# A change to a kernel

A Trainium2 kernel in Tile for eight cores. Each change is traced through the code before it is run; then its result is given, and at the end why.

## The inputs

From the reference program:

~~~python
kernel_name = 'mk_macaron_d1_jaxref_r8_71a774'
~~~

The reference program's inputs, by name, type and shape, before any split over the cores:

~~~text
L0_attn_x: bfloat16 [2, 2048, 256]
L0_attn_conv_w: bfloat16 [3, 256, 192]
L0_attn_conv_b: bfloat16 [192]
L0_attn_wq: bfloat16 [64, 8, 64]
L0_attn_bq: bfloat16 [8, 64]
L0_attn_wk: bfloat16 [64, 8, 64]
L0_attn_bk: bfloat16 [8, 64]
L0_attn_wv: bfloat16 [64, 8, 64]
L0_attn_bv: bfloat16 [8, 64]
L0_attn_wo: bfloat16 [8, 64, 64]
L0_attn_bo: bfloat16 [64]
L0_attn_proj_w: bfloat16 [64, 256]
L0_attn_proj_b: bfloat16 [256]
L0_ffn_gate_up_proj: bfloat16 [8, 352, 256]
L0_ffn_down_proj: bfloat16 [8, 256, 176]
L0_ffn_router_w: bfloat16 [8, 256]
~~~

## The kernel

This version passes the check below.

~~~python
import numpy as np
import concourse.bass as bass
import concourse.tile as tile
from concourse import mybir
BF = mybir.dt.bfloat16
FH = mybir.dt.float16
F32 = mybir.dt.float32
ACTF = mybir.ActivationFunctionType
ALU = mybir.AluOpType
AX = mybir.AxisListType
GROUPS = [list(range(8))]
def input_shard_spec():
    return {"L0_attn_x": ("core_a", ("core_b", "hbm"), None)}
def kernel(tc, ins, outs):
    nc = tc.nc
    V, S, G, T, DS = nc.vector, nc.scalar, nc.gpsimd, nc.tensor, nc.sync
    ins = {k: v[tuple(slice(None) for _ in v.shape)] for k, v in ins.items()}
    x = ins["L0_attn_x"]
    out = outs[0][:, :, :]
    with tc.sbuf_pool(name="const", bufs=1) as cp, \
            tc.sbuf_pool(name="work", bufs=2) as wp, \
            tc.psum_pool(name="ps", bufs=1) as pp:
        def ps(shape, dt, *_):
            n = int(np.prod(shape[1:]))
            t = pp.tile([128, 512 if dt == F32 else 1024], dt, tag="r", bufs=8, name="ps")
            v = t[0:shape[0], 0:n]
            if len(shape) == 3:
                v = v.rearrange("p (a b) -> p a b", a=shape[1])
            elif len(shape) == 4:
                v = v.rearrange("p (a b c) -> p a b c", a=shape[1], b=shape[2])
            return v
        wz = cp.tile([128, 512], BF, name="wz")
        V.memset(wz[:], 0.0)
        def ident(dt, name):
            t = cp.tile([128, 128], dt, name=name)
            G.memset(t[:], 0.0)
            G.affine_select(out=t[:], in_=t[:], compare_op=ALU.not_equal, fill=1.0, base=0,
                            pattern=[[-1, 128]], channel_multiplier=1)
            return t
        idb = ident(BF, "idb")
        idh = ident(FH, "idh")
        tb = cp.tile([128, 1], F32, name="tb")
        V.memset(tb[:], 0.0)
        S.activation(out=tb[:], in_=tb[:], func=ACTF.Silu)
        mh = cp.tile([128, 2], F32, name="mh")
        V.memset(mh[:], -0.5)
        xv = x.rearrange("a (t p) d -> p (a t) d", p=128)
        xs = [None] * 4
        xh = []
        for half in (1, 0):
            t = cp.tile([128, 2, 256], BF, name="xs%d" % half)
            (DS if half else S).dma_start(out=t[:], in_=xv[:, half * 2:half * 2 + 2, :])
            xs[half * 2], xs[half * 2 + 1] = t[:, 0, :], t[:, 1, :]
        gsrc = ins["L0_ffn_gate_up_proj"].rearrange("e r d -> (e r d)").rearrange("(s p f) -> p s f", s=2, p=128)
        wn = []
        JC = [(0, 3), (3, 6), (6, 9), (9, 11)]
        def load_wn(c):
            a, b = JC[c]
            t = cp.tile([128, 2, (b - a) * 256], BF, name="wn%d" % c)
            (DS, S)[c % 2].dma_start(out=t[:], in_=gsrc[:, :, a * 256:b * 256])
            wn.append(t)
        load_wn(0)
        rwn = cp.tile([8, 256], BF, name="rwn")
        S.dma_start(out=rwn[:], in_=ins["L0_ffn_router_w"])
        load_wn(1)
        wqkv = cp.tile([64, 3, 512], BF, name="wqkv")
        won = cp.tile([128, 4, 64], BF, name="won")
        pw = cp.tile([64, 256], BF, name="pw")
        for i, n in enumerate(("wq", "wk", "wv")):
            DS.dma_start(out=wqkv[:, i, :], in_=ins["L0_attn_" + n].rearrange("d h k -> d (h k)"))
        load_wn(2)
        load_wn(3)
        S.dma_start(out=won[:], in_=ins["L0_attn_wo"].rearrange("h k o -> (h k) o").rearrange("(c p) o -> p c o", p=128))
        S.dma_start(out=pw[:], in_=ins["L0_attn_proj_w"])
        dn = []
        for dt in range(2):
            t = cp.tile([128, 8, 176], BF, name="dn%d" % dt)
            DS.dma_start(out=t[:], in_=ins["L0_ffn_down_proj"][:, dt * 128:(dt + 1) * 128, :].rearrange("e p h -> p e h"))
            dn.append(t[:].rearrange("p e h -> p (e h)"))
        cw = cp.tile([128, 3, 2, 192], BF, name="cw")
        for t in range(3):
            DS.dma_start(out=cw[:, t, :, :],
                         in_=ins["L0_attn_conv_w"][t, :, :].rearrange("(k p) c -> p k c", p=128))
        bqv = cp.tile([128, 2, 4], BF, name="bqv")
        cb = cp.tile([128, 2], BF, name="cb")
        bo = cp.tile([64, 1], BF, name="bo")
        pbn = cp.tile([1, 256], BF, name="pbn")
        with nc.allow_non_contiguous_dma(reason="small bias columns"):
            DS.dma_start(out=bqv[:, 0, :], in_=ins["L0_attn_bq"].rearrange("h k -> (h k)").rearrange("(c p) -> p c", p=128))
            DS.dma_start(out=bqv[:, 1, :], in_=ins["L0_attn_bv"].rearrange("h k -> (h k)").rearrange("(c p) -> p c", p=128))
            cbs = ins["L0_attn_conv_b"]
            DS.dma_start(out=cb[0:64, 0:1], in_=cbs[64:128].unsqueeze(1))
            DS.dma_start(out=cb[64:128, 0:1], in_=cbs[64:128].unsqueeze(1))
            DS.dma_start(out=cb[0:64, 1:2], in_=cbs[0:64].unsqueeze(1))
            DS.dma_start(out=cb[64:128, 1:2], in_=cbs[128:192].unsqueeze(1))
            DS.dma_start(out=bo[:], in_=ins["L0_attn_bo"].unsqueeze(1))
            DS.dma_start(out=pbn[:], in_=ins["L0_attn_proj_b"].unsqueeze(0))
        pid = DS.partition_id()
        selt = np.zeros((8, 8), np.float32)
        for r in range(8):
            if r % 4:
                selt[r, r - 1] = 1.0
        seld = nc.inline_tensor(selt, name="halo_sel")
        hsel = cp.tile([128, 8], F32, name="hsel")
        DS.dma_start(out=hsel[:], in_=seld[bass.ds(pid, 1), :].partition_broadcast(128))
        pwm = ps([128, 512], F32, "t", 2)
        for i in range(6):
            T.matmul(pwm[:], lhsT=wz[:, 0:128], rhs=wz[:], start=True, stop=True)
        def ln_stats(src, tag):
            n = len(src)
            st = wp.tile([128, n, 6], F32, tag="st" + tag, name="st", bufs=4)
            mv = wp.tile([128, n, 2], F32, tag="mv" + tag, name="mv", bufs=4)
            for t in range(n):
                V.bn_stats(out=st[:, t, :], in_=src[t])
                V.bn_aggr(out=mv[:, t, :], in_=st[:, t, :])
            rs = wp.tile([128, n], F32, tag="rs" + tag, name="rs", bufs=4)
            ve = wp.tile([128, n], F32, tag="ve" + tag, name="ve", bufs=4)
            G.tensor_scalar(out=ve[:], in0=mv[:, :, 1], scalar1=1e-5, scalar2=None, op0=ALU.add)
            G.tensor_tensor(out=rs[:], in0=ve[:], in1=mh[:, 0:n], op=ALU.pow)
            return mv, rs
        def norm(src, mv, rs, t, tag):
            h = wp.tile([128, 256], FH, tag="h" + tag, name="h", bufs=4)
            V.tensor_scalar(out=h[:], in0=src, scalar1=mv[:, t, 0:1], scalar2=rs[:, t:t + 1],
                            op0=ALU.subtract, op1=ALU.mult)
            return h
        def transpose_h(h):
            pt = ps([128, 2, 128], FH, "t", 2)
            for k in range(2):
                T.transpose(pt[:, k, :], h[:, k * 128:(k + 1) * 128], idh[:])
            return pt
        h1T = [cp.tile([128, 2, 128], FH, name="h1T%d" % i) for i in range(4)]
        xT = cp.tile([128, 2, 512], BF, name="xT")
        lnx = [None, None]
        def ln_x(half):
            lnx[half] = ln_stats([xs[half * 2], xs[half * 2 + 1]], "a%d" % half)
            yield
            h = [norm(xs[half * 2 + c], lnx[half][0], lnx[half][1], c, "a") for c in (1, 0)]
            yield
            for c in (1, 0):
                pt = transpose_h(h[1 - c])
                S.copy(out=h1T[half * 2 + c][:], in_=pt[:])
                yield
        selT = cp.tile([8, 8, 16], FH, name="selT")
        G.memset(selT[:], 0.0)
        G.affine_select(out=selT[:], in_=selT[:], compare_op=ALU.not_equal, fill=1.0, base=0,
                        pattern=[[-1, 8], [0, 16]], channel_multiplier=1)
        onesb = cp.tile([128, 128], BF, name="onesb")
        V.memset(onesb[:], 1.0)
        wT = [cp.tile([128, 2, 2, 128], BF, name="wT%d" % j) for j in range(11)]
        dT = [cp.tile([128, min(4, 11 - j), 256], BF, name="dT%d" % j) for j in (0, 4, 8)]
        def wt_transpose(j):
            pt = ps([128, 2, 2, 128], BF, "t", 2)
            w = wn[j // 3]
            o = (j % 3) * 256
            for k in range(2):
                for s in range(2):
                    T.transpose(pt[:, k, s, :], w[:, s, o + k * 128:o + (k + 1) * 128], idb[:])
            src = pt[:].rearrange("p k s (e g q) -> p g (k s e) q", g=2, q=16)
            dst = wT[j][:].rearrange("p g k (e q) -> p g (k e) q", q=16)
            if j % 2:
                S.copy(out=dst, in_=src)
            else:
                V.tensor_copy(out=dst, in_=src)
        def dn_transpose(i):
            n = min(4, 11 - i * 4)
            pt = ps([128, n, 2, 128], BF, "t", 2)
            for jj in range(n):
                for dt in range(2):
                    T.transpose(pt[:, jj, dt, :], dn[dt][:, bass.DynSlice(i * 4 + jj, 128, 11)], idb[:])
            (S.copy if i % 2 else V.tensor_copy)(
                out=dT[i][:].rearrange("p j d -> p (j d)"), in_=pt[:].rearrange("p j t d -> p (j t d)"))
        def router(lg, n, tag, res):
            m8 = wp.tile([128, n, 8], F32, tag="m8" + tag, name="m8")
            for t in range(n):
                V.max(out=m8[:, t, :], in_=lg[:, t, :])
            df = wp.tile([128, n], F32, tag="df" + tag, name="df")
            V.tensor_tensor(out=df[:], in0=m8[:, :, 0], in1=m8[:, :, 1], op=ALU.subtract)
            th = wp.tile([128, n], F32, tag="th" + tag, name="th")
            S.activation(out=th[:], in_=df[:], func=ACTF.Tanh, scale=0.5)
            hi = wp.tile([128, n], F32, tag="hi" + tag, name="hi")
            V.tensor_scalar(out=hi[:], in0=th[:], scalar1=0.5, scalar2=None, op0=ALU.mult)
            lo = wp.tile([128, n], F32, tag="lo" + tag, name="lo")
            V.tensor_scalar(out=lo[:], in0=th[:], scalar1=-0.25, scalar2=0.25, op0=ALU.mult, op1=ALU.add)
            bc = lambda a: a.unsqueeze(2).broadcast_to([128, n, 8])
            g1 = wp.tile([128, n, 8], F32, tag="g1" + tag, name="g1")
            V.tensor_tensor(out=g1[:], in0=lg[:], in1=bc(m8[:, :, 0]), op=ALU.is_ge)
            g2 = wp.tile([128, n, 8], F32, tag="g2" + tag, name="g2")
            V.tensor_tensor(out=g2[:], in0=lg[:], in1=bc(m8[:, :, 1]), op=ALU.is_ge)
            V.tensor_tensor(out=g1[:], in0=g1[:], in1=bc(hi[:]), op=ALU.mult)
            V.tensor_tensor(out=g1[:], in0=g1[:], in1=bc(lo[:]), op=ALU.add)
            cwt = wp.tile([128, n, 8], FH, tag="cwt" + tag, name="cwt")
            V.tensor_tensor(out=cwt[:], in0=g1[:], in1=g2[:], op=ALU.mult)
            yield
            pt = ps([8, n, 128], FH, "t", 2)
            for t in range(n):
                T.transpose(pt[:, t, :], cwt[:, t, :], idh[:])
            cT = wp.tile([8, n * 128], FH, tag="cT" + tag, name="cT")
            V.tensor_copy(out=cT[:], in_=pt[:].rearrange("e t p -> e (t p)"))
            yield
            px = ps([128, n * 128], F32, "t", 2)
            T.matmul(px[:], lhsT=selT[:].rearrange("e a b -> e (a b)"), rhs=cT[:], start=True, stop=True)
            cwx = wp.tile([128, n * 128], FH, tag="cwx" + tag, name="cwx")
            S.copy(out=cwx[:], in_=px[:])
            res.append(cwx)
        JG = [(0, 4), (4, 8), (8, 11)]
        def gate_up(hT, su, silus):
            for gi, (j0, j1) in enumerate(JG):
                n = j1 - j0
                pg = ps([128, n, 128], F32)
                pu = ps([128, n, 128], F32)
                for pt, g in ((pg, 0), (pu, 1)):
                    for j in range(j0, j1):
                        for k in range(2):
                            T.matmul(pt[:, j - j0, :], lhsT=wT[j][:, g, k, :], rhs=hT[:, k, :],
                                     start=(k == 0), stop=(k == 1))
                sg = wp.tile([128, 4, 128], FH, tag="sg", name="sg", bufs=4)
                silus.append(S.activation(out=sg[:, 0:n, :], in_=pg[:], func=ACTF.Silu))
                t = wp.tile([128, 4, 128], FH, tag="su%d" % gi, name="su", bufs=4)
                V.tensor_tensor(out=t[:, 0:n, :], in0=sg[:, 0:n, :], in1=pu[:], op=ALU.mult)
                su.append(t)
                yield
        def combine(su, cwx):
            act = []
            for gi, (j0, j1) in enumerate(JG):
                n = j1 - j0
                a = wp.tile([128, 4, 128], FH, tag="act%d" % gi, name="act", bufs=3)
                (G if gi == 0 else V).tensor_tensor(out=a[:, 0:n, :], in0=su[gi][:, 0:n, :],
                                                    in1=cwx.unsqueeze(1).broadcast_to([128, n, 128]), op=ALU.mult)
                act.append(a)
            return act
        def down(act):
            pd = ps([128, 256], F32)
            for j in range(11):
                T.matmul(pd[:], lhsT=act[j // 4][:, j % 4, :], rhs=dT[j // 4][:, j % 4, :],
                         start=(j == 0), stop=(j == 10))
            return pd
        rwT = cp.tile([128, 2, 8], BF, name="rwT")
        def first_router():
            pt = ps([128, 2, 8], BF, "t", 2)
            for k in range(2):
                T.transpose(pt[:, k, :], rwn[:, k * 128:(k + 1) * 128], idb[0:8, 0:8])
            V.tensor_copy(out=rwT[:], in_=pt[:])
            for k in range(2):
                pt = ps([128, 512], BF, "t", 2)
                for t in range(4):
                    T.transpose(pt[:, t * 128:(t + 1) * 128], xs[t][:, k * 128:(k + 1) * 128], idb[:])
                S.copy(out=xT[:, k, :], in_=pt[:])
            yield
            pl = ps([128, 5, 8], F32, "t", 2)
            for k in range(2):
                T.matmul(pl[:, 4, :], lhsT=onesb[:], rhs=rwT[:, k, :], start=(k == 0), stop=(k == 1))
            for t in range(4):
                for k in range(2):
                    T.matmul(pl[:, t, :], lhsT=xT[:, k, t * 128:(t + 1) * 128], rhs=rwT[:, k, :],
                             start=(k == 0), stop=(k == 1))
            csw = cp.tile([128, 8], F32, name="csw")
            V.tensor_copy(out=csw[:], in_=pl[:, 4, :])
            lg = wp.tile([128, 4, 8], F32, name="lg")
            for hh in range(2):
                sl = slice(hh * 2, hh * 2 + 2)
                mv, rs = lnx[hh]
                V.tensor_tensor(out=lg[:, sl, :], in0=mv[:, :, 0:1].broadcast_to([128, 2, 8]),
                                in1=csw[:].unsqueeze(1).broadcast_to([128, 2, 8]), op=ALU.mult)
                V.tensor_tensor(out=lg[:, sl, :], in0=pl[:, sl, :], in1=lg[:, sl, :], op=ALU.subtract)
                V.tensor_tensor(out=lg[:, sl, :], in0=lg[:, sl, :], in1=rs[:].unsqueeze(2).broadcast_to([128, 2, 8]), op=ALU.mult)
            yield
            yield from router(lg, 4, "a", cwx1)
            yield
        wqT = cp.tile([128, 4, 128], BF, name="wqT")
        wkT = cp.tile([128, 4, 2, 64], BF, name="wkT")
        wvT = cp.tile([128, 4, 2, 64], BF, name="wvT")
        am = cp.tile([128, 4, 128], FH, name="am")
        ub = cp.tile([128, 4], F32, name="ub")
        wop = cp.tile([128, 4, 256], FH, name="wop")
        bm = cp.tile([128, 4, 256], FH, name="bm")
        cst = cp.tile([128, 256], F32, name="cst")
        cbf = cp.tile([128, 2], F32, name="cbf")
        cwa = cp.tile([128, 3, 2, 2, 2, 64], BF, name="cwa")
        kbd = [cp.tile([128, 2, 128], FH, name="kbd%d" % b) for b in range(4)]
        vb = [cp.tile([128, 65], FH, name="vb%d" % b) for b in range(4)]
        mq = cp.tile([128, 128], BF, name="mq")
        ms = cp.tile([128, 128], BF, name="ms")
        def attn_consts():
            for t in (wqT, wkT, wvT):
                G.memset(t[:], 0.0)
            for b in range(4):
                G.memset(kbd[b][:], 0.0)
                G.memset(vb[b][:, 64:65], 1.0)
            G.memset(mq[:], 0.0)
            G.affine_select(out=mq[:], in_=mq[:], compare_op=ALU.is_ge, fill=-1e9, base=0,
                            pattern=[[-1, 128]], channel_multiplier=1)
            G.memset(ms[:], 0.0)
            G.affine_select(out=ms[:], in_=ms[:], compare_op=ALU.is_ge, fill=-1e9, base=0,
                            pattern=[[1, 128]], channel_multiplier=-1)
        def attn_fold():
            for i, dst in ((0, wqT), (1, wkT), (2, wvT)):
                pt = ps([128, 4, 64], BF, "t", 2)
                for c in range(4):
                    T.transpose(pt[:, c, :], wqkv[:, i, c * 128:(c + 1) * 128], idb[0:64, 0:64])
                if i == 0:
                    V.tensor_copy(out=dst[:, :, 0:64], in_=pt[:])
                else:
                    V.tensor_copy(out=dst[0:64, :, 0, :], in_=pt[0:64, :, :])
                    V.tensor_copy(out=dst[64:128, :, 1, :], in_=pt[64:128, :, :])
                yield
            pt = ps([64, 4, 128], BF, "t", 2)
            for c in range(4):
                T.transpose(pt[:, c, :], won[:, c, :], idb[:])
            woT = cp.tile([64, 4, 128], BF, name="woT")
            S.copy(out=woT[:], in_=pt[:])
            yield
            pa = ps([128, 4, 128], F32, "t", 2)
            for c in range(4):
                T.matmul(pa[:, c, :], lhsT=wqT[:, c, :], rhs=wkT[:, c, :, :].rearrange("p a b -> p (a b)"),
                         start=True, stop=True)
            S.activation(out=am[:], in_=pa[:], func=ACTF.Copy, scale=0.125)
            yield
            for hh in range(2):
                pt = ps([128, 2, 256], F32, "t", 2)
                for c in range(2):
                    T.matmul(pt[:, c, :], lhsT=woT[:, hh * 2 + c, :], rhs=pw[:], start=True, stop=True)
                S.copy(out=wop[:, hh * 2:hh * 2 + 2, :], in_=pt[:])
            yield
            for hh in range(2):
                pt = ps([128, 2, 256], F32, "t", 2)
                for c in range(2):
                    T.matmul(pt[:, c, :], lhsT=wvT[:, hh * 2 + c, :, :].rearrange("p a b -> p (a b)"),
                             rhs=wop[:, hh * 2 + c, :], start=True, stop=True)
                S.copy(out=bm[:, hh * 2:hh * 2 + 2, :], in_=pt[:])
            yield
            pu_ = ps([128, 4], F32, "t", 2)
            for c in range(4):
                T.matmul(pu_[:, c:c + 1], lhsT=wkT[:, c, :, :].rearrange("p a b -> p (a b)"), rhs=bqv[:, 0, c:c + 1],
                         start=True, stop=True)
            V.tensor_scalar(out=ub[:], in0=pu_[:], scalar1=0.125, scalar2=None, op0=ALU.mult)
            yield
            pc = ps([128, 256], F32, "t", 2)
            for c in range(4):
                T.matmul(pc[:], lhsT=bqv[:, 1, c:c + 1].broadcast_to([128, 128]), rhs=wop[:, c, :],
                         start=(c == 0), stop=False)
            T.matmul(pc[:], lhsT=bo[:].broadcast_to([64, 128]), rhs=pw[:], start=False, stop=False)
            T.matmul(pc[:], lhsT=onesb[0:1, :], rhs=pbn[:], start=False, stop=True)
            S.copy(out=cst[:], in_=pc[:])
            G.tensor_copy(out=cbf[:], in_=cb[:])
            G.tensor_copy(out=cwa[:, :, :, 0, 0, :], in_=cw[:, :, :, 64:128])
            G.tensor_copy(out=cwa[:, :, :, 0, 1, :], in_=cw[:, :, :, 64:128])
            G.tensor_copy(out=cwa[:, :, :, 1, 0, :], in_=cw[:, :, :, 0:64])
            G.tensor_copy(out=cwa[:, :, :, 1, 1, :], in_=cw[:, :, :, 128:192])
            yield
        x1 = [cp.tile([128, 256], F32, name="x1_%d" % b) for b in range(4)]
        xr = [cp.tile([128, 256], F32, name="xr_%d" % b) for b in range(4)]
        x2 = [cp.tile([128, 256], F32, name="x2_%d" % b) for b in range(4)]
        h2T = [cp.tile([128, 2, 130], FH, name="h2T%d" % b) for b in range(4)]
        h3T = [cp.tile([128, 2, 128], FH, name="h3T%d" % b) for b in range(4)]
        ob = [cp.tile([128, 256], BF, name="ob%d" % b) for b in range(4)]
        hall = cp.tile([128, 8, 4], FH, name="hall")
        hm = cp.tile([128, 4], FH, name="hm")
        oall = [cp.tile([128, 8, 256], BF, name="oall%d" % b) for b in range(4)]
        sil1, sil2, cwx1 = [], [], []
        def ffn1(b, after_down=None):
            su = []
            yield from gate_up(h1T[b], su, sil1)
            act = combine(su, cwx1[0][:, b * 128:(b + 1) * 128])
            yield
            pd = down(act)
            V.tensor_tensor(out=x1[b][:], in0=pd[:], in1=xs[b], op=ALU.add)
            G.tensor_tensor(out=xr[b][:], in0=x1[b][:], in1=cst[:], op=ALU.add)
            mv, rs = ln_stats([x1[b][:]], "b")
            yield
            h = norm(x1[b][:], mv, rs, 0, "b")
            yield
            pt = transpose_h(h)
            S.copy(out=h2T[b][:, :, 2:130], in_=pt[:])
            if b == 3:
                V.tensor_copy(out=hm[:].rearrange("p (k t) -> p k t", k=2), in_=pt[:, :, 126:128])
            else:
                V.tensor_copy(out=h2T[b + 1][:, :, 0:2], in_=pt[:, :, 126:128])
            yield
        exps = []
        def attention(b):
            pk = ps([128, 2, 128], F32, "t", 2)
            for m in (1, 0):
                i = 0
                for t in range(3):
                    for k in range(2):
                        T.matmul(pk[:, m, :], lhsT=cwa[:, t, k, m, :, :].rearrange("p a b -> p (a b)"),
                                 rhs=h2T[b][:, k, t:t + 128], start=(i == 0), stop=(i == 5))
                        i += 1
            qv = wp.tile([128, 128], FH, tag="qv", name="qv", bufs=4)
            V.tensor_scalar(out=qv[:], in0=pk[:, 1, :], scalar1=cbf[:, 1:2], scalar2=None, op0=ALU.add)
            for par in range(2):
                sl = slice(par * 64, par * 64 + 64)
                S.activation(out=kbd[b][sl, par, :], in_=pk[sl, 0, :], func=ACTF.Identity, bias=cbf[sl, 0:1])
            yield
            pq = ps([128, 4, 128], F32, "t", 2)
            for c in range(4):
                T.matmul(pq[:, c, :], lhsT=am[:, c, :], rhs=qv[:], start=True, stop=True)
            qt = wp.tile([128, 4, 128], FH, tag="qt", name="qt", bufs=4)
            V.tensor_tensor(out=qt[:], in0=pq[:], in1=ub[:].unsqueeze(2).broadcast_to([128, 4, 128]), op=ALU.add)
            pv = ps([128, 128], FH, "t", 2)
            T.transpose(pv[:], qv[:], idh[:])
            S.copy(out=vb[b][:, 0:64], in_=pv[:, 64:128])
            yield
            mn = wp.tile([128, 4, 2], FH, tag="mn", name="mn", bufs=4)
            for hh in range(2):
                p1 = ps([128, 2, 2, 128], F32, "g", 2)
                T.matmul(p1[:].rearrange("p a b s -> p (a b) s"), lhsT=idb[:], rhs=mq[:].unsqueeze(1).broadcast_to([128, 4, 128]),
                         start=True, stop=False)
                for c in range(2):
                    T.matmul(p1[:, c, :, :].rearrange("p a s -> p (a s)"), lhsT=qt[:, hh * 2 + c, :],
                             rhs=kbd[b][:].rearrange("p a s -> p (a s)"), start=False, stop=(c == 1))
                V.tensor_reduce(out=mn[:, hh * 2:hh * 2 + 2, :], in_=p1[:], axis=AX.X, op=ALU.max, negate=True)
            yield
            cx = wp.tile([128, 4, 2, 64], FH, tag="cx", name="cx", bufs=4)
            prs = []
            for par in range(2):
                p2 = ps([128, 4, 128], F32)
                T.matmul(p2[:], lhsT=idb[:], rhs=ms[:].unsqueeze(1).broadcast_to([128, 4, 128]), start=True, stop=False)
                T.matmul(p2[:], lhsT=kbd[b][:, par, :], rhs=qt[:].rearrange("p c q -> p (c q)"), start=False, stop=False)
                for c in range(4):
                    T.matmul(p2[:, c, :], lhsT=mn[:, c, par:par + 1].broadcast_to([128, 128]), rhs=idh[:],
                             start=False, stop=(c == 3))
                pr = wp.tile([128, 4, 128], BF, tag="P%d" % par, name="P", bufs=4)
                exps.append(S.activation(out=pr[:], in_=p2[:], func=ACTF.Exp))
                prs.append(pr)
            yield
            for par in range(2):
                pcx = ps([128, 4, 65], F32)
                for c in range(4):
                    T.matmul(pcx[:, c, :], lhsT=prs[par][:, c, :], rhs=vb[b][:], start=True, stop=True)
                rd = wp.tile([128, 4], F32, tag="rd", name="rd", bufs=4)
                V.reciprocal(out=rd[:], in_=pcx[:, :, 64])
                V.tensor_tensor(out=cx[:, :, par, :], in0=pcx[:, :, 0:64], in1=rd[:].unsqueeze(2).broadcast_to([128, 4, 64]), op=ALU.mult)
            yield
            pt = ps([128, 4, 128], FH, "t", 2)
            for c in range(4):
                T.transpose(pt[:, c, :], cx[:, c, :, :].rearrange("p a d -> p (a d)"), idh[:])
            cxT = wp.tile([128, 4, 128], FH, tag="cxT", name="cxT", bufs=4)
            S.copy(out=cxT[:], in_=pt[:])
            yield
            po = ps([128, 256], F32, "d", 2)
            for c in range(4):
                T.matmul(po[:], lhsT=cxT[:, c, :], rhs=bm[:, c, :], start=(c == 0), stop=(c == 3))
            V.tensor_tensor(out=x2[b][:], in0=po[:], in1=xr[b][:], op=ALU.add)
            mv, rs = ln_stats([x2[b][:]], "c")
            yield
            h = norm(x2[b][:], mv, rs, 0, "c")
            yield
            pt = transpose_h(h)
            S.copy(out=h3T[b][:], in_=pt[:])
            yield
        def ffn2(b):
            pl2 = ps([128, 1, 8], F32)
            for k in range(2):
                T.matmul(pl2[:, 0, :], lhsT=h3T[b][:, k, :], rhs=rwT[:, k, :], start=(k == 0), stop=(k == 1))
            lg2 = wp.tile([128, 1, 8], F32, tag="lg2", name="lg2")
            V.tensor_copy(out=lg2[:], in_=pl2[:])
            su, cwx = [], []
            rt, gu = router(lg2, 1, "b", cwx), gate_up(h3T[b], su, sil2)
            for _ in range(3):
                next(rt, None)
                yield
                next(gu, None)
                yield
            act = combine(su, cwx[0][:])
            yield
            pd = down(act)
            V.tensor_tensor(out=ob[b][:], in0=pd[:], in1=x2[b][:], op=ALU.add)
            inc = cc.remote_dma_broadcast_einops(oall[b][:], ob[b][:], remote_sem=cc.sems[b], repeat="R p f -> S p R f")
            cc.wait_inc(cc.sems[b], inc, acquire=[oall[b][:]])
            DS.dma_start(out=of[:, b, :, :], in_=oall[b][:])
            yield
        def nosync(after, before, why):
            tc.add_manual_dep(after.ins, before.ins.name,
                              mybir.DependencyInfo(mybir.DependencyClass.NoSync, mybir.DependencyReason.DATA), reason=why)
        of = out.rearrange("a t d -> (a t) d").rearrange("(r b p) d -> p b r d", r=8, p=128)
        def halo_send():
            inc = cc.remote_dma_broadcast_einops(hall[:], hm[:], remote_sem=cc.sems[4], repeat="R p f -> S p R f")
            cc.wait_inc(cc.sems[4], inc, acquire=[hall[:]])
            yield
        def halo_recv():
            hw_ = cp.tile([128, 8, 4], F32, name="hw_")
            V.tensor_tensor(out=hw_[:], in0=hall[:], in1=hsel[:].unsqueeze(2).broadcast_to([128, 8, 4]), op=ALU.mult)
            with nc.allow_low_precision(reason="one nonzero term"):
                V.tensor_reduce(out=h2T[0][:, :, 0:2], in_=hw_[:].rearrange("p r (k t) -> p k t r", k=2), axis=AX.X, op=ALU.add)
            yield
        def consts():
            attn_consts()
            yield
        def seq(f, n):
            for i in range(n):
                f(i)
                yield
        plan = """
            l1 l1 W W l1 r W W l0 C r l0 l1 f3 r W W f2 W W f3 r W W W f2 r l0 l0
            f3 w w f2 w D w D w D w w f3 w f2 w f3
            f1 f3 f2 f1 f3 hs f2 f1 f2 f0 f1 f0 f1 f0 a3 f1 f0 f1 a3 f0
            a2 a3 a2 f0 a3 f0 a2 hr a1 a0 a2 a3 a1 a0 a2 a1 a3 a0 a2 a3 a1 a2 a3 a0 a2 a3 a1 g3 a2 a0
            g3 a1 g3 a0 g3 a1 g3 a0 g2 g3 a1 a0 g2 a1 g2 g3 a0 g2 g2 g3 g1 g2 g0 g1 g2 g1 g1 g2
            g1 g1 g0 g1 g0 g0 g1 g0 g0 g0 g0
        """.split()
        with tc.collective(replica_groups=GROUPS, shared_outs=[hall[:]] + [o[:] for o in oall], sems=5) as cc:
            gens = {"l1": ln_x(1), "l0": ln_x(0), "W": seq(wt_transpose, 11), "D": seq(dn_transpose, 3),
                    "r": first_router(), "w": attn_fold(), "C": consts(), "hs": halo_send(), "hr": halo_recv()}
            for b in range(4):
                gens["f%d" % b], gens["a%d" % b], gens["g%d" % b] = ffn1(b), attention(b), ffn2(b)
            for k in plan:
                next(gens[k], None)
            for k, g in gens.items():
                for _ in g:
                    print("left over", k)
            nosync(exps[0], sil1[-1], "exp table after silu")
            for e in exps:
                nosync(sil2[0], e, "silu table after exp")
~~~

## The check

Each version is built for the chip and then run in the instruction-level simulator with its race detector on. The run must end, and the outputs must be finite and agree with the reference within bounds. A version can fail by a data race, a semaphore race, a deadlock, NaN or inf, wrong values, a read of memory that it has not written, or a refusal by the build. The simulator fills memory that was never written with NaN and refuses most reads of bytes that still belong to an earlier tile. Tile gives a tile its slot at its first write; tiles of one tag take their slots in the order in which the code first writes them, while other ready work may be reordered; a deadlock over slots is found when the kernel is built. The race detector takes semaphore waits and drains, with what follows from them, as order. Queue order serves between TensorE's matmuls and transposes, except in the row-tile case below; on another engine it does not order a compute instruction's write after an earlier compute instruction's read, whatever the distance. It also counts as data races, when nothing orders them, two engines on one PSUM bank and 32-partition quadrant, reads included; two matmuls from different row tiles of one tiling mode into one bank and quadrant; and two Pool instructions in which different Q7 cores both read or both write the same 16 partitions, the cores being counted from each operand's start partition. A wait on an engine's compute instruction covers its earlier compute instructions. Most reads of SBUF or PSUM bytes last written under another tensor's name are refused, padding included.

## Change 1, to the kernel above

~~~diff
--- before.py
+++ after.py
@@ -10,7 +10,10 @@
 AX = mybir.AxisListType
 GROUPS = [list(range(8))]
 def input_shard_spec():
-    return {"L0_attn_x": ("core_a", ("core_b", "hbm"), None)}
+    every = ("core_a", "core_b", "hbm")
+    return {"L0_attn_x": ("core_a", ("core_b", "hbm"), None),
+            "L0_ffn_gate_up_proj": (every, None, None),
+            "L0_ffn_down_proj": (every, None, None)}
 def kernel(tc, ins, outs):
     nc = tc.nc
     V, S, G, T, DS = nc.vector, nc.scalar, nc.gpsimd, nc.tensor, nc.sync
@@ -44,39 +47,30 @@
         S.activation(out=tb[:], in_=tb[:], func=ACTF.Silu)
         mh = cp.tile([128, 2], F32, name="mh")
         V.memset(mh[:], -0.5)
+        gsrc = ins["L0_ffn_gate_up_proj"][0, :, :].rearrange("(g h) d -> h g d", g=2)
+        HC = [(0, 128), (128, 176)]
+        gn = []
+        for h0, h1 in HC:
+            t = cp.tile([h1 - h0, 2, 256], BF, name="gn%d" % h0)
+            DS.dma_start(out=t[:], in_=gsrc[h0:h1, :, :])
+            gn.append(t)
         xv = x.rearrange("a (t p) d -> p (a t) d", p=128)
         xs = [None] * 4
-        xh = []
         for half in (1, 0):
             t = cp.tile([128, 2, 256], BF, name="xs%d" % half)
-            (DS if half else S).dma_start(out=t[:], in_=xv[:, half * 2:half * 2 + 2, :])
+            S.dma_start(out=t[:], in_=xv[:, half * 2:half * 2 + 2, :])
             xs[half * 2], xs[half * 2 + 1] = t[:, 0, :], t[:, 1, :]
-        gsrc = ins["L0_ffn_gate_up_proj"].rearrange("e r d -> (e r d)").rearrange("(s p f) -> p s f", s=2, p=128)
-        wn = []
-        JC = [(0, 3), (3, 6), (6, 9), (9, 11)]
-        def load_wn(c):
-            a, b = JC[c]
-            t = cp.tile([128, 2, (b - a) * 256], BF, name="wn%d" % c)
-            (DS, S)[c % 2].dma_start(out=t[:], in_=gsrc[:, :, a * 256:b * 256])
-            wn.append(t)
-        load_wn(0)
+        dnn = cp.tile([128, 2, 176], BF, name="dnn")
+        DS.dma_start(out=dnn[:], in_=ins["L0_ffn_down_proj"][0, :, :].rearrange("(t p) h -> p t h", p=128))
         rwn = cp.tile([8, 256], BF, name="rwn")
         S.dma_start(out=rwn[:], in_=ins["L0_ffn_router_w"])
-        load_wn(1)
         wqkv = cp.tile([64, 3, 512], BF, name="wqkv")
         won = cp.tile([128, 4, 64], BF, name="won")
         pw = cp.tile([64, 256], BF, name="pw")
         for i, n in enumerate(("wq", "wk", "wv")):
-            DS.dma_start(out=wqkv[:, i, :], in_=ins["L0_attn_" + n].rearrange("d h k -> d (h k)"))
-        load_wn(2)
-        load_wn(3)
+            (DS, S)[i % 2].dma_start(out=wqkv[:, i, :], in_=ins["L0_attn_" + n].rearrange("d h k -> d (h k)"))
         S.dma_start(out=won[:], in_=ins["L0_attn_wo"].rearrange("h k o -> (h k) o").rearrange("(c p) o -> p c o", p=128))
         S.dma_start(out=pw[:], in_=ins["L0_attn_proj_w"])
-        dn = []
-        for dt in range(2):
-            t = cp.tile([128, 8, 176], BF, name="dn%d" % dt)
-            DS.dma_start(out=t[:], in_=ins["L0_ffn_down_proj"][:, dt * 128:(dt + 1) * 128, :].rearrange("e p h -> p e h"))
-            dn.append(t[:].rearrange("p e h -> p (e h)"))
         cw = cp.tile([128, 3, 2, 192], BF, name="cw")
         for t in range(3):
             DS.dma_start(out=cw[:, t, :, :],
@@ -146,29 +140,39 @@
                         pattern=[[-1, 8], [0, 16]], channel_multiplier=1)
         onesb = cp.tile([128, 128], BF, name="onesb")
         V.memset(onesb[:], 1.0)
-        wT = [cp.tile([128, 2, 2, 128], BF, name="wT%d" % j) for j in range(11)]
-        dT = [cp.tile([128, min(4, 11 - j), 256], BF, name="dT%d" % j) for j in (0, 4, 8)]
-        def wt_transpose(j):
-            pt = ps([128, 2, 2, 128], BF, "t", 2)
-            w = wn[j // 3]
-            o = (j % 3) * 256
+        JG = [(0, 4), (4, 8), (8, 11)]
+        ws = [cp.tile([128, (j1 - j0) * 64], BF, name="ws%d" % j0) for j0, j1 in JG]
+        wT = [cp.tile([128, 8, (j1 - j0) * 64], BF, name="wT%d" % j0) for j0, j1 in JG]
+        dsd = [cp.tile([h1 - h0, 256], BF, name="dsd%d" % h0) for h0, h1 in HC]
+        dT = [cp.tile([128, (h1 - h0) // 16, 256], BF, name="dT%d" % h0) for h0, h1 in HC]
+        def own_transpose():
+            pt = ps([128, 4, 176], BF)
             for k in range(2):
-                for s in range(2):
-                    T.transpose(pt[:, k, s, :], w[:, s, o + k * 128:o + (k + 1) * 128], idb[:])
-            src = pt[:].rearrange("p k s (e g q) -> p g (k s e) q", g=2, q=16)
-            dst = wT[j][:].rearrange("p g k (e q) -> p g (k e) q", q=16)
-            if j % 2:
-                S.copy(out=dst, in_=src)
-            else:
-                V.tensor_copy(out=dst, in_=src)
-        def dn_transpose(i):
-            n = min(4, 11 - i * 4)
-            pt = ps([128, n, 2, 128], BF, "t", 2)
-            for jj in range(n):
-                for dt in range(2):
-                    T.transpose(pt[:, jj, dt, :], dn[dt][:, bass.DynSlice(i * 4 + jj, 128, 11)], idb[:])
-            (S.copy if i % 2 else V.tensor_copy)(
-                out=dT[i][:].rearrange("p j d -> p (j d)"), in_=pt[:].rearrange("p j t d -> p (j t d)"))
+                for g in range(2):
+                    for i, (h0, h1) in enumerate(HC):
+                        T.transpose(pt[:, k * 2 + g, h0:h1], gn[i][:, g, k * 128:(k + 1) * 128], idb[0:h1 - h0, 0:h1 - h0])
+            for i, (j0, j1) in enumerate(JG):
+                (S.copy if i == 1 else V.tensor_copy)(
+                    out=ws[i][:].rearrange("p (q c j) -> p c j q", q=16, c=4),
+                    in_=pt[:, :, j0 * 16:j1 * 16].rearrange("p c (j q) -> p c j q", q=16))
+                inc = cc.remote_dma_broadcast_einops(wT[i][:], ws[i][:], remote_sem=cc.sems[5 + i], repeat="R p f -> S p R f")
+                cc.wait_inc(cc.sems[5 + i], inc, acquire=[wT[i][:]])
+            yield
+            inc = 0
+            for i, (h0, h1) in enumerate(HC):
+                pt = ps([h1 - h0, 256], BF)
+                for t in range(2):
+                    T.transpose(pt[:, t * 128:(t + 1) * 128], dnn[:, t, h0:h1], idb[:])
+                V.tensor_copy(out=dsd[i][:], in_=pt[:])
+                inc += cc.remote_dma_broadcast_einops(dT[i][:].rearrange_multi_partition("(r q) j d -> r q j d", q=16), dsd[i][:],
+                                                      remote_sem=cc.sems[8], repeat="R (j q) d -> S R q j d", sizes={"q": 16})
+            cc.wait_inc(cc.sems[8], inc, acquire=[t[:] for t in dT])
+            yield
+        def w_tile(j, g, k):
+            i = j // 4
+            j0, j1 = JG[i]
+            w = wT[i][:].rearrange("p e (i c) -> p (e i) c", i=16)
+            return w[:, :, (k * 2 + g) * (j1 - j0) + j - j0]
         def router(lg, n, tag, res):
             m8 = wp.tile([128, n, 8], F32, tag="m8" + tag, name="m8")
             for t in range(n):
@@ -202,7 +206,6 @@
             cwx = wp.tile([128, n * 128], FH, tag="cwx" + tag, name="cwx")
             S.copy(out=cwx[:], in_=px[:])
             res.append(cwx)
-        JG = [(0, 4), (4, 8), (8, 11)]
         def gate_up(hT, su, silus):
             for gi, (j0, j1) in enumerate(JG):
                 n = j1 - j0
@@ -211,7 +214,7 @@
                 for pt, g in ((pg, 0), (pu, 1)):
                     for j in range(j0, j1):
                         for k in range(2):
-                            T.matmul(pt[:, j - j0, :], lhsT=wT[j][:, g, k, :], rhs=hT[:, k, :],
+                            T.matmul(pt[:, j - j0, :], lhsT=w_tile(j, g, k), rhs=hT[:, k, :],
                                      start=(k == 0), stop=(k == 1))
                 sg = wp.tile([128, 4, 128], FH, tag="sg", name="sg", bufs=4)
                 silus.append(S.activation(out=sg[:, 0:n, :], in_=pg[:], func=ACTF.Silu))
@@ -231,7 +234,7 @@
         def down(act):
             pd = ps([128, 256], F32)
             for j in range(11):
-                T.matmul(pd[:], lhsT=act[j // 4][:, j % 4, :], rhs=dT[j // 4][:, j % 4, :],
+                T.matmul(pd[:], lhsT=act[j // 4][:, j % 4, :], rhs=dT[j // 8][:, j % 8, :],
                          start=(j == 0), stop=(j == 10))
             return pd
         rwT = cp.tile([128, 2, 8], BF, name="rwT")
@@ -277,21 +280,16 @@
         cbf = cp.tile([128, 2], F32, name="cbf")
         cwa = cp.tile([128, 3, 2, 2, 2, 64], BF, name="cwa")
         kbd = [cp.tile([128, 2, 128], FH, name="kbd%d" % b) for b in range(4)]
-        vb = [cp.tile([128, 65], FH, name="vb%d" % b) for b in range(4)]
+        vb = [cp.tile([128, 64], FH, name="vb%d" % b) for b in range(4)]
         mq = cp.tile([128, 128], BF, name="mq")
-        ms = cp.tile([128, 128], BF, name="ms")
         def attn_consts():
             for t in (wqT, wkT, wvT):
                 G.memset(t[:], 0.0)
             for b in range(4):
                 G.memset(kbd[b][:], 0.0)
-                G.memset(vb[b][:, 64:65], 1.0)
             G.memset(mq[:], 0.0)
             G.affine_select(out=mq[:], in_=mq[:], compare_op=ALU.is_ge, fill=-1e9, base=0,
                             pattern=[[-1, 128]], channel_multiplier=1)
-            G.memset(ms[:], 0.0)
-            G.affine_select(out=ms[:], in_=ms[:], compare_op=ALU.is_ge, fill=-1e9, base=0,
-                            pattern=[[1, 128]], channel_multiplier=-1)
         def attn_fold():
             for i, dst in ((0, wqT), (1, wkT), (2, wvT)):
                 pt = ps([128, 4, 64], BF, "t", 2)
@@ -399,38 +397,40 @@
             V.tensor_tensor(out=qt[:], in0=pq[:], in1=ub[:].unsqueeze(2).broadcast_to([128, 4, 128]), op=ALU.add)
             pv = ps([128, 128], FH, "t", 2)
             T.transpose(pv[:], qv[:], idh[:])
-            S.copy(out=vb[b][:, 0:64], in_=pv[:, 64:128])
-            yield
-            mn = wp.tile([128, 4, 2], FH, tag="mn", name="mn", bufs=4)
+            S.copy(out=vb[b][:], in_=pv[:, 64:128])
+            yield
+            mn = wp.tile([128, 8], F32, tag="mn", name="mn", bufs=4)
+            p1s = []
             for hh in range(2):
-                p1 = ps([128, 2, 2, 128], F32, "g", 2)
-                T.matmul(p1[:].rearrange("p a b s -> p (a b) s"), lhsT=idb[:], rhs=mq[:].unsqueeze(1).broadcast_to([128, 4, 128]),
-                         start=True, stop=False)
+                p1 = ps([128, 4, 128], F32)
+                T.matmul(p1[:], lhsT=idb[:], rhs=mq[:].unsqueeze(1).broadcast_to([128, 4, 128]), start=True, stop=False)
                 for c in range(2):
-                    T.matmul(p1[:, c, :, :].rearrange("p a s -> p (a s)"), lhsT=qt[:, hh * 2 + c, :],
+                    T.matmul(p1[:, c * 2:c * 2 + 2, :].rearrange("p a s -> p (a s)"), lhsT=qt[:, hh * 2 + c, :],
                              rhs=kbd[b][:].rearrange("p a s -> p (a s)"), start=False, stop=(c == 1))
-                V.tensor_reduce(out=mn[:, hh * 2:hh * 2 + 2, :], in_=p1[:], axis=AX.X, op=ALU.max, negate=True)
-            yield
+                V.tensor_reduce(out=mn[:, hh * 4:hh * 4 + 4], in_=p1[:], axis=AX.X, op=ALU.max, negate=True)
+                p1s.append(p1)
+            yield
+            pr = wp.tile([128, 8, 128], BF, tag="P", name="P", bufs=4)
+            den = wp.tile([128, 8], F32, tag="den", name="den", bufs=4)
+            for h in range(8):
+                exps.append(S.activation(out=pr[:, h, :], in_=p1s[h // 4][:, h % 4, :], func=ACTF.Exp,
+                                         bias=mn[:, h:h + 1], accum_out=den[:, h:h + 1]))
+            rd = wp.tile([128, 8], F32, tag="rd", name="rd", bufs=4)
+            V.reciprocal(out=rd[:], in_=den[:])
+            yield
+            pt = ps([128, 8, 128], BF)
+            for h in range(8):
+                T.transpose(pt[:, h, :], pr[:, h, :], idb[:])
+            prT = [wp.tile([128, 4, 128], BF, tag="PT%d" % i, name="PT", bufs=4) for i in range(2)]
+            S.copy(out=prT[0][:], in_=pt[:, 0:4, :])
+            V.tensor_copy(out=prT[1][:], in_=pt[:, 4:8, :])
+            yield
+            pcx = ps([128, 8, 64], F32)
+            for h in range(8):
+                T.matmul(pcx[:, h, :], lhsT=prT[h // 4][:, h % 4, :], rhs=vb[b][:], start=True, stop=True)
             cx = wp.tile([128, 4, 2, 64], FH, tag="cx", name="cx", bufs=4)
-            prs = []
-            for par in range(2):
-                p2 = ps([128, 4, 128], F32)
-                T.matmul(p2[:], lhsT=idb[:], rhs=ms[:].unsqueeze(1).broadcast_to([128, 4, 128]), start=True, stop=False)
-                T.matmul(p2[:], lhsT=kbd[b][:, par, :], rhs=qt[:].rearrange("p c q -> p (c q)"), start=False, stop=False)
-                for c in range(4):
-                    T.matmul(p2[:, c, :], lhsT=mn[:, c, par:par + 1].broadcast_to([128, 128]), rhs=idh[:],
-                             start=False, stop=(c == 3))
-                pr = wp.tile([128, 4, 128], BF, tag="P%d" % par, name="P", bufs=4)
-                exps.append(S.activation(out=pr[:], in_=p2[:], func=ACTF.Exp))
-                prs.append(pr)
-            yield
-            for par in range(2):
-                pcx = ps([128, 4, 65], F32)
-                for c in range(4):
-                    T.matmul(pcx[:, c, :], lhsT=prs[par][:, c, :], rhs=vb[b][:], start=True, stop=True)
-                rd = wp.tile([128, 4], F32, tag="rd", name="rd", bufs=4)
-                V.reciprocal(out=rd[:], in_=pcx[:, :, 64])
-                V.tensor_tensor(out=cx[:, :, par, :], in0=pcx[:, :, 0:64], in1=rd[:].unsqueeze(2).broadcast_to([128, 4, 64]), op=ALU.mult)
+            V.tensor_tensor(out=cx[:].rearrange("p c a d -> p (c a) d"), in0=pcx[:],
+                            in1=rd[:].unsqueeze(2).broadcast_to([128, 8, 64]), op=ALU.mult)
             yield
             pt = ps([128, 4, 128], FH, "t", 2)
             for c in range(4):
@@ -484,24 +484,19 @@
             with nc.allow_low_precision(reason="one nonzero term"):
                 V.tensor_reduce(out=h2T[0][:, :, 0:2], in_=hw_[:].rearrange("p r (k t) -> p k t r", k=2), axis=AX.X, op=ALU.add)
             yield
-        def consts():
+        plan = """
+            o l1 l1 o l0 l1 r w w l1 r w l0 r w w r l0 l0 w w w w r
+            f3 f2 f3 f2 f3 f1 f2 f3 f2 f3 f1 f2 f3 f1 f2 f3 hs f1 f2
+            f0 f1 f0 f1 f0 a3 f1 f0 f1 a3 f0
+            a2 a3 a2 f0 a3 f0 a2 hr
+            a1 a0 a3 a2 a1 a0 a3 a2 a1 a3 a0 a2 a1 a3 a2 a0 a1 a3 a2 a3 a0 g3 a1 a2 g3 a2 a0 a1 g3 a0 a1 g3 g2 a0 a1 g3 g2
+            a0 a1 g3 a0 g2 g3 g2 g2 g1 g3 g2 g0 g1 g2 g1 g2 g1 g1 g1 g0 g1 g0 g0 g1 g0 g0 g0 g0
+        """.split()
+        with tc.collective(replica_groups=GROUPS, sems=9,
+                           shared_outs=[t[:] for t in [hall] + dT + oall + wT]) as cc:
+            gens = {"l1": ln_x(1), "l0": ln_x(0), "o": own_transpose(),
+                    "r": first_router(), "w": attn_fold(), "hs": halo_send(), "hr": halo_recv()}
             attn_consts()
-            yield
-        def seq(f, n):
-            for i in range(n):
-                f(i)
-                yield
-        plan = """
-            l1 l1 W W l1 r W W l0 C r l0 l1 f3 r W W f2 W W f3 r W W W f2 r l0 l0
-            f3 w w f2 w D w D w D w w f3 w f2 w f3
-            f1 f3 f2 f1 f3 hs f2 f1 f2 f0 f1 f0 f1 f0 a3 f1 f0 f1 a3 f0
-            a2 a3 a2 f0 a3 f0 a2 hr a1 a0 a2 a3 a1 a0 a2 a1 a3 a0 a2 a3 a1 a2 a3 a0 a2 a3 a1 g3 a2 a0
-            g3 a1 g3 a0 g3 a1 g3 a0 g2 g3 a1 a0 g2 a1 g2 g3 a0 g2 g2 g3 g1 g2 g0 g1 g2 g1 g1 g2
-            g1 g1 g0 g1 g0 g0 g1 g0 g0 g0 g0
-        """.split()
-        with tc.collective(replica_groups=GROUPS, shared_outs=[hall[:]] + [o[:] for o in oall], sems=5) as cc:
-            gens = {"l1": ln_x(1), "l0": ln_x(0), "W": seq(wt_transpose, 11), "D": seq(dn_transpose, 3),
-                    "r": first_router(), "w": attn_fold(), "C": consts(), "hs": halo_send(), "hr": halo_recv()}
             for b in range(4):
                 gens["f%d" % b], gens["a%d" % b], gens["g%d" % b] = ffn1(b), attention(b), ffn2(b)
             for k in plan:
~~~

### Trace

1. The diff, hunk by hunk.
- Shard spec: `L0_ffn_gate_up_proj` and `L0_ffn_down_proj` are split by expert over eight cores.
- Loads: `gn0` [128,2,256], `gn128` [48,2,256] and `dnn` [128,2,176] replace `wn*` and `dn*`; some queues change.
- `own_transpose`: PSUM tag `r`; `ws*`, `dsd*`, shared `wT*`, `dT*`; semaphores 5 to 8.
- `w_tile`, and `dT[j // 8]` in `down`: new indices.
- Consts: `vb` narrows to 64 columns; `ms` goes.
- Attention: query-major softmax with `accum_out`, then transposes; tags `mn`, `P`, `den`, `rd`, `PT0`, `PT1`, `cx`.
- Plan, `sems=9`, larger `shared_outs`; `attn_consts()` is called directly.

2. Shards. Each core has gate/up [1,352,256], so `[0, :, :]` is its expert. Does expert number equal rank? The x split is `core_a`, then (`core_b`, `hbm`), and the output is written as `(r b p)`. The flat order core_a, core_b, hbm is the same as `every`, so slot R holds expert R.

3. Hidden-index mapping. The old layout was h = q*11+j. Now `pt[:, :, j0*16:j1*16]` is read as `(j q)`, so h = j*16+q. First trip, h=0: j=0, q=0. Middle, h=100: j=6, q=4. Last, h=175: j=10, q=15. The down side uses `"R (j q) d -> S R q j d"` with q=16: `dsd0` gives j 0..7 and `dsd128` gives j 8..10. `dT[j // 8][:, j % 8, :]` reads 10 as dT[1], slot 2. Both sides use one mapping, and a hidden permutation cancels in the sum.

4. `w_tile`. `ws[i]` is `(q c j)` with c = k*2+g; for group 0 an element is at q*16 + c*4 + j. `wT[i]` [128,8,256] becomes `(e i) c` with i=16, and column (k*2+g)*4 + j is taken: 128 columns at step 16, ordered e*16+q. For j=10, n=3: column c*3+2, step 12. That partition order, e*16+q, matches `selT`, whose `(a b)` repeats expert a 16 times, and dT's `(r q)`. The copy out of PSUM as c,j,q has three free dimensions, equal on both sides.

5. PSUM widths in `own_transpose`. `pt` [128,4,176] BF is 1408 bytes of one bank. The Trainium skill's page on PSUM says that a 2-byte transpose writes pairs as words. Starts are (c*176+h0)*2 bytes: 0, 256, 352, 608 for c=0 and 1, and so on to c=3; all are multiples of 4, and counts 128 and 48 are even. The `dnn` transposes write 128 columns at 0 and 256 bytes. Identities are 128, 48 and 128 square, matching the inputs' partitions. Transposes of K=128 and K=48 both start at partition 0, in queue order.

6. Remote sends. wT group i: one broadcast on `cc.sems[5 + i]`, then `wait_inc` by the returned `inc`, acquiring that tile. For i=0,1,2 that is 5, 6, 7. dT: `inc +=` over two broadcasts and one wait on `cc.sems[8]` for the total, acquiring both tiles. Can one broadcast's increments satisfy a partial wait? There is only one wait and it is for the total. Halo has 4, outputs 0 to 3; nine semaphores are declared. Every core sends before it waits, so the waits have no cycle.

7. The dT transfer steps partitions in `(j q)`. The Trainium skill's DMA page warns that a later dimension stepping partitions mis-addresses when handed over as one plain pattern. Here the destination is formed by `rearrange_multi_partition` and the source by an einops string with `sizes`; how it divides into descriptors is not printed. For a fixed j both sides are 16 consecutive partitions, so a legal division exists. The printed lines show no fault, though this is the least visible access.

8. Attention numerics. `p1` row is the query, column the key; `mq` keeps key ≤ query and adds -1e9 elsewhere. Index within `p1` is c*2+a, so h = hh*4 + c*2 + a; h=5 is hh=1, c=0, a=1. `mn[:, h]` is the negated maximum in F32, so Exp's argument is at most about 0, and the diagonal is unmasked, so den is at least about 1. `accum_out` gives one column per head, all eight before `reciprocal`. Transposes make key-by-query, and `pcx` = probs times vb. `"p c a d -> p (c a) d"` restores h = c*2+a. Correct.

9. Sizes: `pt` [128,8,128] BF is 2048 bytes; `pcx` [128,8,64] F32 is 2048 bytes. The eight `start=True` matmuls finish alone on disjoint columns, so clearing bits harms nothing. In `p1` the mask matmul starts over the whole bank and the rest accumulate. S and V both read the transpose bank for `prT` (and for `ws`); do they collide? They are accesses to one tile's bank, which Tile serialises.

10. Plan, producers first. Line 1: `o` twice, `l1` four, `l0` four, `r` five, `w` nine: all complete, `cwx1` appended at the fifth `r`, before f3's fourth step. r2 needs both `lnx`; `l0` has run once by then. f3 and f2 reach seven on line 2; `hs` follows f3's `hm`. f1's seventh precedes the first a2; f0's seventh and `hr` precede a1 and a0. Each h2T is whole before reading.

11. Slots. `p1s` holds two of eight banks across a yield. Can that deadlock? The exps need only `mn`, written just before, so their release does not need a later tag-`r` tile. Does `nosync(sil2[0], e)` pin g3's banks? The exps fall at a3 on line 4 and a2, a1, a0 on line 5, all before the first g3. `sil1[-1]` is traced before exps[0]. `P`, `PT`, `den`, `rd`, `mn` have four buffers for four blocks, so none is reused. g3 follows a3's tenth step, and g2, g1, g0 likewise follow theirs.

12. Removed pieces. `vb`'s ones column and `ms` have no remaining readers. `attn_consts()` precedes every `attn_fold` write and every `attention` write, so zeroed halves of wkT, wvT and kbd stay in order. Space: `wn` (11264 bytes per partition) and `dn` go; wT stays 11264 and added staging is smaller.

13. Weighing. No fault is found. The riskiest new access is the split-partition dT broadcast; `cc.wait_inc(cc.sems[8], inc, acquire=...)` orders its readers, and its mapping agrees with the gate/up side. The forecast is a pass, with doubt left to the unprinted transfer helper.

Verdict before the run: it passes the check (chance of passing: 82 in 100).

### Result

The version passed the check.

## Why change 1 passed

A near version read memory that it had not written, or went out of bounds:

~~~text
concourse.bass_interp.WorkerFailure: Worker process crashed during simulation: 1 (exit code 1), 2 (exit code 1), 3 (exit code 1), 4 (exit code 1), 5 (exit code 1), 6 (exit code 1), 7 (exit code 1), 8 (exit code 1)
Worker 1 raised RuntimeError: Attempt to read data for sbuf tensor h3T3_228 (id: 82) accessed memory that's uninitialized
(The other workers' errors are in this exception's `raised`, and on stderr.)
~~~

From that version to this one:

~~~diff
--- before.py
+++ after.py
@@ -489,7 +489,7 @@
             f3 f2 f3 f2 f3 f1 f2 f3 f2 f3 f1 f2 f3 f1 f2 f3 hs f1 f2
             f0 f1 f0 f1 f0 a3 f1 f0 f1 a3 f0
-            a2 a3 a2 f0 a3 f0 a2 hr a1 a0 a3 a2 a1 a0 a3 a1 a2 a0 a3 a1 a2 a0 a3 a1 a2 a0 a3 a1 a2 g3 a0 a3 a2
-            g3 a1 g3 a0 g3 a1 g3 a0 g2 g3 a1 a0 g2 a1 g2 g3 a0 g2 g2 g3 g1 g2 g0 g1 g2 g1 g1 g2
-            g1 g1 g0 g1 g0 g0 g1 g0 g0 g0 g0
+            a2 a3 a2 f0 a3 f0 a2 hr
+            a1 a0 a3 a2 a1 a0 a3 a2 a1 a3 a0 a2 a1 a3 a2 a0 a1 a3 a2 a3 a0 g3 a1 a2 g3 a2 a0 a1 g3 a0 a1 g3 g2 a0 a1 g3 g2
+            a0 a1 g3 a0 g2 g3 g2 g2 g1 g3 g2 g0 g1 g2 g1 g2 g1 g1 g1 g0 g1 g0 g0 g1 g0 g0 g0 g0
         """.split()
         with tc.collective(replica_groups=GROUPS, sems=9,
~~~

The weakest place is the printed order in `plan`. Attention now takes ten steps per block: the new transpose of `pr` adds one `yield`. Only the tenth runs `S.copy(out=h3T[b][:], in_=pt[:])`, while the first step of `ffn2(b)` runs matmuls on `h3T[b][:, k, :]`. The code is emitted in plan order, so Tile can order the read after the write only if the write comes first.

In the passing plan `a3` occurs twice on the third line, twice on the fourth and six times on the fifth before the first `g3`: ten. `a2`, `a1` and `a0` also reach ten before the first `g2`, `g1` and `g0`.

In the near version `a3` occurs nine times before its first `g3`; the tenth comes after it, in `g3 a0 a3 a2`. The router matmul of `ffn2(3)` therefore reads `h3T[3]` unwritten, which is what the message names: "sbuf tensor h3T3_228 ... uninitialized". The differing lines are all in the plan: they change its order and add one `a2`. In the near version `a2` occurs only nine times in all, so its tenth step is left to the loop after the plan, and `h3T[2]` too is read before it is written.

The rule is the check's, in the message: a matmul's read of an operand not yet written is refused. The other new parts agree in the code: the h = j*16+q mapping is used for gate/up and down, and `cc.wait_inc(cc.sems[8], inc, acquire=[t[:] for t in dT])` makes readers of `dT` wait for both broadcasts' total.

The trace in hindsight. The forecast was right. Step 11 decided it, with "g3 follows a3's tenth step, and g2, g1, g0 likewise follow theirs": a recount gives ten steps in `attention` and ten `a3` before the first `g3`. The step states this without printing the counts, and it is the point where the near version has nine.

Step 2 rested on an unprinted link between mesh order and rank R, and step 7 on the unprinted transfer helper. The pass settles both for the simulator; on a chip they are not run.

To carry over. When a change adds a `yield` to a generator driven by a hand-written plan, recount that generator's steps and check that its last, writing step stands before the first step of the reader in the plan.
